# A change to a kernel

A Trainium2 kernel in Tile for eight cores. Each change is traced through the code before it is run; then its result is given, and at the end why.

## The reference

~~~python
import numpy as np
import jax
import jax.numpy as jnp
def _softmax(x, axis=-1):
    return jax.nn.softmax(x, axis=axis)
def _gelu(x):
    return jax.nn.gelu(x, approximate=True)
def _silu(x):
    return jax.nn.silu(x)
def _sigmoid(x):
    return jax.nn.sigmoid(x)
def _layernorm(x, axis=-1, eps=1e-05):
    m = jnp.mean(x, axis=axis, keepdims=True)
    v = jnp.var(x, axis=axis, keepdims=True)
    return (x - m) / jnp.sqrt(v + eps)
def _scatter_add(tgt, idx, src, axis=0):
    return tgt.at[idx].add(src)
def _segment_sum(src, seg, n):
    return jax.ops.segment_sum(src, seg, n)
kernel_name = 'mk_prb_d1_jaxref_r8_6be1d0'
def setup_float32(seed: int=0):
    np.random.seed(seed)
    _w = jnp.asarray
    def _L0_attn_setup():
        import jax, jax.numpy as jnp
        import numpy as np
        import math
        HIDDEN = 128
        HEADS = 16
        HEAD_DIM = HIDDEN // HEADS
        B, S = (2, 256)
        def _xavier(key, shape):
            fan_in, fan_out = (shape[1], shape[0])
            limit = math.sqrt(6.0 / (fan_in + fan_out))
            return jax.random.uniform(key, shape, jnp.float32, -limit, limit)
        key = jax.random.key(0)
        ks = jax.random.split(key, 5)
        x = jax.random.normal(ks[0], (B, S, HIDDEN), jnp.float32)
        Wq = _xavier(ks[1], (HIDDEN, HIDDEN))
        Wk = _xavier(ks[2], (HIDDEN, HIDDEN))
        Wv = _xavier(ks[3], (HIDDEN, HIDDEN))
        Wo = _xavier(ks[4], (HIDDEN, HIDDEN))
        bq = jnp.zeros((HIDDEN,), jnp.float32)
        bk = jnp.zeros((HIDDEN,), jnp.float32)
        bv = jnp.zeros((HIDDEN,), jnp.float32)
        bo = jnp.zeros((HIDDEN,), jnp.float32)
        return {'x': x, 'Wq': Wq, 'bq': bq, 'Wk': Wk, 'bk': bk, 'Wv': Wv, 'bv': bv, 'Wo': Wo, 'bo': bo}
    _L0_attn_in = _L0_attn_setup()
    def _L0_ffn_setup():
        import jax, jax.numpy as jnp
        import numpy as np
        key = jax.random.key(0)
        k1, k2, k3 = jax.random.split(key, 3)
        B, T, D, E = (4, 256, 128, 8)
        x = jax.random.normal(k1, (B, T, D), dtype=jnp.float32)
        gate_w = jax.random.normal(k2, (E, D), dtype=jnp.float32) * (1.0 / np.sqrt(D))
        bound = float(np.sqrt(6.0 / (D + D)))
        We = jax.random.uniform(k3, (E, D, D), dtype=jnp.float32, minval=-bound, maxval=bound)
        return {'x': x, 'gate_w': gate_w, 'We': We}
    _L0_ffn_in = _L0_ffn_setup()
    _d = {'L0_attn_x': _L0_attn_in['x'], 'L0_attn_Wq': _L0_attn_in['Wq'], 'L0_attn_bq': _L0_attn_in['bq'], 'L0_attn_Wk': _L0_attn_in['Wk'], 'L0_attn_bk': _L0_attn_in['bk'], 'L0_attn_Wv': _L0_attn_in['Wv'], 'L0_attn_bv': _L0_attn_in['bv'], 'L0_attn_Wo': _L0_attn_in['Wo'], 'L0_attn_bo': _L0_attn_in['bo'], 'L0_ffn_gate_w': _L0_ffn_in['gate_w'], 'L0_ffn_We': _L0_ffn_in['We']}
    _x0 = _d['L0_attn_x']
    _d['L0_attn_x'] = jax.random.normal(jax.random.fold_in(jax.random.key(0), 1), (32, 256, 128), dtype=_x0.dtype)
    del _x0
    return _d
def reference_float32(L0_attn_x, L0_attn_Wq, L0_attn_bq, L0_attn_Wk, L0_attn_bk, L0_attn_Wv, L0_attn_bv, L0_attn_Wo, L0_attn_bo, L0_ffn_gate_w, L0_ffn_We):
    def _L0_attn_ref(x, Wq, bq, Wk, bk, Wv, bv, Wo, bo):
        import jax, jax.numpy as jnp
        import numpy as np
        import math
        HIDDEN = 128
        HEADS = 16
        HEAD_DIM = HIDDEN // HEADS
        B, S = (2, 256)
        def _xavier(key, shape):
            fan_in, fan_out = (shape[1], shape[0])
            limit = math.sqrt(6.0 / (fan_in + fan_out))
            return jax.random.uniform(key, shape, jnp.float32, -limit, limit)
        b, s, d = x.shape
        h, hd = (HEADS, HEAD_DIM)
        q = (x @ Wq.T + bq).reshape(b, s, h, hd).transpose(0, 2, 1, 3)
        k = (x @ Wk.T + bk).reshape(b, s, h, hd).transpose(0, 2, 1, 3)
        v = (x @ Wv.T + bv).reshape(b, s, h, hd).transpose(0, 2, 1, 3)
        scores = jnp.einsum('bhqd,bhkd->bhqk', q, k) / math.sqrt(hd)
        causal = jnp.tril(jnp.ones((s, s), bool))
        scores = jnp.where(causal, scores, -jnp.inf)
        attn = jax.nn.softmax(scores, axis=-1)
        out = jnp.einsum('bhqk,bhkd->bhqd', attn, v)
        out = out.transpose(0, 2, 1, 3).reshape(b, s, d)
        return out @ Wo.T + bo
    def _L0_ffn_ref(x, gate_w, We):
        import jax, jax.numpy as jnp
        import numpy as np
        top_k = 2
        logits = jnp.einsum('btd,ed->bte', x, gate_w)
        top_val, top_idx = jax.lax.top_k(logits, top_k)
        top_w = jax.nn.softmax(top_val, axis=-1)
        y_all = jnp.einsum('btd,edm->btem', x, We)
        x_experts = jnp.take_along_axis(y_all, top_idx[..., None], axis=2)
        out = jnp.sum(x_experts * top_w[..., None], axis=2)
        return out
    x = L0_attn_x
    xn = _layernorm(x, axis=-1)
    x = x + _L0_attn_ref(xn, L0_attn_Wq, L0_attn_bq, L0_attn_Wk, L0_attn_bk, L0_attn_Wv, L0_attn_bv, L0_attn_Wo, L0_attn_bo) + _L0_ffn_ref(xn, L0_ffn_gate_w, L0_ffn_We)
    return x
_drawn_inputs = setup_float32
def setup_float32(seed=0):
    import zlib
    import numpy as np
    out = dict(_drawn_inputs(seed))
    spreads = {'L0_attn_bq': (0.0, 0.582),
     'L0_attn_bk': (0.0, 0.8),
     'L0_attn_bv': (0.0, 0.1),
     'L0_attn_bo': (0.0, 0.1)}
    factors = {}
    for name, (base, spread) in spreads.items():
        noise = np.random.default_rng([zlib.crc32(name.encode()), seed]).standard_normal(out[name].shape)
        drawn = base * np.exp(spread * noise) if base else spread * noise
        out[name] = jnp.asarray(drawn.astype(out[name].dtype))
    for name, factor in factors.items():
        out[name] = (out[name] * factor).astype(out[name].dtype)
    return out
def setup_inputs():
    return {k: jnp.asarray(v).astype(jnp.bfloat16) for k, v in setup_float32(0).items()}
def reference(**inputs):
    out = reference_float32(**{k: v.astype(jnp.float32) for k, v in inputs.items()})
    return jax.tree.map(lambda v: v.astype(jnp.bfloat16), out)
~~~

## The kernel

This version passes the check below.

~~~python
import numpy as np
import ml_dtypes
from concourse import mybir
import concourse.bass as bass
from concourse.libnrt import (
    PhysicalAddress,
    get_dma_mask_from_physical,
    logical_to_physical_core_id,
)
BF = mybir.dt.bfloat16
F32 = mybir.dt.float32
AF = mybir.ActivationFunctionType
OP = mybir.AluOpType
AX = mybir.AxisListType
NEG = -1e30
def input_shard_spec():
    return {"L0_attn_x": (("core_a", "core_b", "hbm"), None, None)}
def bc(ap, axis, n):
    ap = ap.unsqueeze(axis)
    shape = list(ap.shape)
    shape[axis] = n
    return ap.to_broadcast(shape)
def constants():
    p = np.arange(128)
    ident = np.eye(128)
    r = p % 32
    col = np.arange(128)
    maskl = (r[:, None] == (col % 32)[None, :]).astype(np.float64)
    nat = 2 * (r % 16) + r // 16
    maskr = np.where(nat[:, None] > nat[None, 0:32], NEG, 0.0)
    kmask = ((p[:, None] % 32) // 8 == np.arange(128)[None, :] // 32).astype(np.float64)
    vmask = (p[:, None] // 32 == np.arange(4)[None, :]).astype(np.float64)
    selbo = np.zeros((128, 128))
    selbo[8, :] = 1.0
    ones = np.ones((128, 128))
    parts = dict(ident=ident, maskl=maskl, maskr=maskr, kmask=kmask,
                 vmask=vmask, selbo=selbo, ones=ones)
    off, o = {}, 0
    for k, v in parts.items():
        off[k] = (o, o + v.shape[1])
        o += v.shape[1]
    blob = np.concatenate(list(parts.values()), axis=1).astype(ml_dtypes.bfloat16)
    return blob, off
CHUNKS = [[0, 4], [1, 3], [2, 5, 6, 7]]
PIECES = {0: [(0, 128)], 1: [(32, 32), (64, 64)], 2: [(64, 64)], 3: [(96, 32)]}
def kernel(tc, ins, outs):
    nc = tc.nc
    x = ins["L0_attn_x"]
    out = outs[0]
    blob, off = constants()
    blob_d = nc.inline_tensor(blob.view(np.uint8), name="cblob").bitcast(BF)
    NB = blob.shape[1]
    scale = float(1.0 / np.sqrt(8.0))
    nc.scalar.preload_act_table_set("natural_log_exp_and_others")
    wscr = nc.dram_tensor("wscr", [64, 128], BF)
    with tc.sbuf_pool(name="sb", bufs=1) as sb, tc.sbuf_pool(name="eb", bufs=6) as eb, \
            tc.psum_pool(name="ps", bufs=1) as ps:
        def T(shape, dt, name):
            return sb.tile(shape, dt, name=name)
        xt = T([128, 4, 2, 128], BF, "xt")
        cb = T([128, NB], BF, "cb")
        rows = T([9, 128], BF, "rows")
        w4 = T([128, 4, 128], BF, "w4")
        we = T([128, 8, 128], BF, "we")
        C = {k: cb[:, a:b] for k, (a, b) in off.items()}
        bcol = T([128, 4], BF, "bcol")
        def xload(b0, b1):
            nc.sync.dma_start(out=xt[:, b0:b1].rearrange("p b t d -> p b (t d)"),
                              in_=x[b0:b1].rearrange("b (p t) d -> p b (t d)", t=2))
        def wload(i, n):
            nc.sync.dma_start(out=w4[:, i], in_=ins["L0_attn_" + n][:, :])
        for i, n in enumerate(["bq", "bk"]):
            nc.gpsimd.dma_start(out=bcol[:, i:i + 1], in_=ins["L0_attn_" + n][:].unsqueeze(1))
        xload(0, 1)
        nc.sync.dma_start(out=cb[:], in_=blob_d[:, :])
        wload(1, "Wk")
        wload(0, "Wq")
        xload(1, 4)
        wload(2, "Wv")
        nc.sync.dma_start(out=rows[0:8, :], in_=ins["L0_ffn_gate_w"][:, :])
        wload(3, "Wo")
        nc.sync.dma_start(out=we[:], in_=ins["L0_ffn_We"][:, :, :].rearrange("e d m -> d e m"))
        nc.gpsimd.dma_start(out=bcol[:, 2:3], in_=ins["L0_attn_bv"][:].unsqueeze(1))
        nc.gpsimd.dma_start(out=rows[8:9, :], in_=ins["L0_attn_bo"][:].unsqueeze(0))
        SA = ps.tile([128, 3, 512], F32, name="SA")
        SB = ps.tile([128, 2, 512], F32, name="SB")
        AV = ps.tile([128, 2, 4, 4, 9], F32, name="AV")
        MI = ps.tile([128, 512], F32, name="MI")
        FV = ps.tile([128, 512], F32, name="FV")
        MIb = MI[:].bitcast(BF).rearrange("p (a b) -> p a b", b=128)
        FVb = FV[:].bitcast(BF).rearrange("p (a b) -> p a b", b=128)
        SBb = SB[:].rearrange("p a b -> p (a b)").bitcast(BF).rearrange("p (a b) -> p a b", b=128)
        stats = T([128, 8, 6], F32, "stats")
        mv = T([128, 8, 2], F32, "mv")
        lnv = T([128, 8], F32, "lnv")
        rstd = T([128, 8], F32, "rstd")
        epsc = T([128, 1], F32, "epsc")
        xn = T([128, 8, 128], BF, "xn")
        xT = T([128, 8, 128], BF, "xT")
        xnT = T([128, 4, 8, 2, 16], BF, "xnT")
        wT = T([128, 4, 128], BF, "wT")
        gT = T([128, 8], BF, "gT")
        bT = T([128, 4], F32, "bT")
        bqs = T([128, 1], F32, "bqs")
        bvb = T([128, 128], BF, "bvb")
        QT = T([128, 4, 256], BF, "QT")
        KT = T([128, 4, 8, 32], BF, "KT")
        Kz = T([128, 4, 8, 128], BF, "Kz")
        Vc = T([128, 4, 32, 9], BF, "Vc")
        Vx = T([128, 4, 32, 4, 9], BF, "Vx")
        vm = T([128, 4], F32, "vm")
        at = T([128, 4, 2, 128], BF, "at")
        attnT = T([128, 4, 256], BF, "attnT")
        rec = T([128, 4, 2, 16], F32, "rec")
        xc = T([128, 4, 256], F32, "xc")
        cbc = T([128, 128], F32, "cbc")
        wbt = T([128, 8, 8, 128], BF, "wbt")
        xs = T([128, 8, 8, 128], BF, "xs")
        yo = T([128, 4, 256], BF, "yo")
        recv = T([128, 8, 4, 256], BF, "recv")
        mm = nc.tensor.matmul
        def ln_stats(b):
            for t in range(2):
                nc.vector.bn_stats(stats[:, 2 * b + t], xt[:, b, t])
            for t in range(2):
                nc.vector.bn_aggr(mv[:, 2 * b + t], stats[:, 2 * b + t])
        def ln_rstd(b0, b1):
            s = slice(2 * b0, 2 * b1)
            nc.scalar.activation(lnv[:, s], mv[:, s, 1], AF.Ln, bias=epsc[:], scale=1.0)
            nc.scalar.activation(rstd[:, s], lnv[:, s], AF.Exp, scale=-0.5)
        def ln_xn(b):
            for i in (2 * b, 2 * b + 1):
                nc.vector.tensor_scalar(xn[:, i], xt[:, b, i % 2], mv[:, i, 0:1], rstd[:, i:i + 1],
                                        OP.subtract, OP.mult)
        def xTrans(b0, b1):
            n = 2 * (b1 - b0)
            for i in range(n):
                nc.tensor.transpose(FVb[:, i], xt[:, b0 + i // 2, i % 2], C["ident"])
            nc.scalar.activation(xT[:, 2 * b0:2 * b1], FVb[:, 0:n], AF.Copy)
        def xnTrans(b):
            for t in range(2):
                nc.tensor.transpose(MIb[:, t], xn[:, 2 * b + t], C["ident"])
            nc.vector.tensor_copy(xnT[:, b].rearrange("d k t p -> d t k p"),
                                  MIb[:, 0:2].rearrange("d t (k p) -> d t k p", p=16))
        def wtr(i, j):
            for k in range(i, j):
                nc.tensor.transpose(SBb[:, k], w4[:, k], C["ident"])
        def wev(i, j):
            nc.scalar.activation(wT[:, i:j], SBb[:, i:j], AF.Copy)
        def bias():
            nc.vector.tensor_copy(bT[:, 0:2], bcol[:, 0:2])
            nc.vector.tensor_scalar(bqs[:], bT[:, 0:1], scale, None, OP.mult)
        def wgate():
            nc.tensor.transpose(FVb[:, 7, 0:8], rows[0:8, :], C["ident"][0:8, 0:8])
            nc.vector.tensor_copy(gT[:], FVb[:, 7, 0:8])
        def qk(b, split=False):
            r = xnT[:, b].rearrange("d k t p -> d (k t p)")
            mm(MI[:, 256:512], lhsT=wT[:, 1], rhs=r, start=True, stop=True)
            mm(MI[:, 0:256], lhsT=wT[:, 0], rhs=r, start=True, stop=True)
            nc.vector.tensor_scalar(KT[:, b].rearrange("d k p -> d (k p)"), MI[:, 256:512],
                                    bT[:, 1:2], None, OP.add)
            nc.scalar.activation(QT[:, b], MI[:, 0:256], AF.Identity, bias=bqs[:], scale=scale)
            kz = Kz[:, b].rearrange("p k (j c) -> p k j c", j=4)
            km = C["kmask"].rearrange("p (j c) -> p j c", j=4)
            for ks in ([slice(0, 8, 4), slice(1, 4), slice(5, 8)] if split else [slice(0, 8)]):
                n = len(range(8)[ks])
                nc.vector.tensor_tensor(kz[:, ks], bc(KT[:, b, ks], 2, 4), bc(km, 1, n), OP.mult)
        def vproj(b):
            wv = wT[:, 2].rearrange("d (s j e) -> d j s e", s=4, j=4)
            for kb in range(8):
                l = xnT[:, b, kb].rearrange("d t p -> d (t p)")
                for j in range(4):
                    mm(MI[32 * j:32 * j + 32, 32 * kb:32 * kb + 32], lhsT=l, rhs=wv[:, j],
                       start=(kb == 0), stop=(kb == 7), skip_group_check=True)
            nc.vector.tensor_copy(Vc[:, b, :, 0:8], MI[:, 0:256].rearrange("p (a e) -> p a e", e=8))
            for j in range(4):
                nc.gpsimd.tensor_scalar(Vx[:, b, :, j], Vc[:, b], vm[:, j:j + 1], 1.0, OP.mult, OP.mult)
        def gates_mm():
            for i in range(8):
                mm(FV[:, 128 + 8 * i:136 + 8 * i], lhsT=xT[:, i], rhs=gT[:], start=(i == 0), stop=(i == 7),
                   skip_group_check=True)
            mm(FV[:, 192:200], lhsT=C["ones"], rhs=gT[:], start=False, stop=True, skip_group_check=True)
        def gates():
            z0 = T([128, 8, 8], F32, "z0")
            G = T([128, 8], F32, "G")
            nc.vector.tensor_copy(G[:], FV[:, 192:200])
            mg = T([128, 8, 8], F32, "mg")
            v1 = T([128, 8], F32, "v1")
            v2 = T([128, 8], F32, "v2")
            eq = T([128, 8, 8], F32, "eq")
            z2 = T([128, 8, 8], F32, "z2")
            sel = T([128, 8, 8], F32, "sel")
            ez = T([128, 8, 8], F32, "ez")
            sm = T([128, 8], F32, "sm")
            rs = T([128, 8], F32, "rs")
            wb = T([128, 8, 8], BF, "wb")
            V = nc.vector
            V.tensor_tensor(mg[:], bc(mv[:, :, 0], 2, 8), bc(G[:], 1, 8), OP.mult)
            V.tensor_tensor(z0[:], FV[:, 128:192].rearrange("p (a e) -> p a e", e=8), mg[:], OP.subtract)
            V.tensor_reduce(v1[:], z0[:], AX.X, OP.max)
            V.tensor_tensor(z0[:], z0[:], bc(v1[:], 2, 8), OP.subtract)
            V.tensor_scalar(eq[:], z0[:], 0.0, -3e38, OP.is_ge, OP.mult)
            V.tensor_tensor(z2[:], z0[:], eq[:], OP.add)
            V.tensor_reduce(v2[:], z2[:], AX.X, OP.max)
            V.tensor_tensor(sel[:], z0[:], bc(v2[:], 2, 8), OP.is_ge)
            V.tensor_tensor(z0[:], z0[:], bc(rstd[:], 2, 8), OP.mult)
            nc.scalar.activation(ez[:], z0[:], AF.Exp)
            V.tensor_tensor(ez[:], ez[:], sel[:], OP.mult)
            V.tensor_reduce(sm[:], ez[:], AX.X, OP.add)
            V.reciprocal(rs[:], sm[:])
            V.tensor_tensor(wb[:], ez[:], bc(rs[:], 2, 8), OP.mult)
            self_wb.append(wb)
        self_wb = []
        def wtrans():
            wb = self_wb[0]
            V = nc.vector
            nc.tensor.transpose(FVb[0:64, 6], wb[:].rearrange("p a e -> p (a e)"), C["ident"])
            wts = T([64, 128], BF, "wts")
            V.tensor_copy(wts[:], FVb[0:64, 6])
            nc.sync.dma_start(out=wscr[:, :], in_=wts[:])
            for h in range(4):
                nc.sync.dma_start(
                    out=wbt[:, 2 * h:2 * h + 2].rearrange("p a e q -> p (a e q)"),
                    in_=wscr[16 * h:16 * h + 16, :].rearrange("a q -> (a q)").partition_broadcast(128))
        def xscale(b):
            for i in (2 * b, 2 * b + 1):
                eng = nc.vector if i % 4 != 3 else nc.gpsimd
                eng.tensor_tensor(xs[:, i].rearrange("d e (k p) -> d e k p", p=16),
                                        bc(xnT[:, i // 2, :, i % 2], 1, 8),
                                        wbt[:, i].rearrange("d e (k p) -> d e k p", p=16), OP.mult)
        def resid():
            nc.vector.tensor_copy(bvb[:], bcol[:, 2:3].to_broadcast([128, 128]))
            mm(FV[:, 256:384], lhsT=bvb[:], rhs=wT[:, 3], start=True, stop=False)
            mm(FV[:, 256:384], lhsT=C["selbo"][0:9, :], rhs=rows[:], start=False, stop=True)
            nc.vector.tensor_copy(cbc[:], FV[:, 256:384])
            for b in range(4):
                nc.gpsimd.tensor_tensor(xc[:, b].rearrange("p (t d) -> p t d", t=2), xt[:, b],
                                        bc(cbc[:], 1, 2), OP.add)
        def fill_mm(g, chunks):
            st = (SA, SB)[g % 2]
            m = len(chunks)
            os_ = [0] * m
            depth = max(len(CHUNKS[c]) for (_, c, _) in chunks)
            for n in range(depth):
                for i, (b, c, s) in enumerate(chunks):
                    if n >= len(CHUNKS[c]):
                        continue
                    kb = CHUNKS[c][n]
                    W = 256 - 32 * kb
                    R = slice(32 * s, 32 * s + 32)
                    mm(st[:, i, os_[i]:os_[i] + W], lhsT=Kz[R, b, kb], rhs=QT[R, b, 32 * kb:256],
                       start=(n == 0), stop=False, skip_group_check=True)
                for i, (b, c, s) in enumerate(chunks):
                    if n >= len(CHUNKS[c]):
                        continue
                    R = slice(32 * s, 32 * s + 32)
                    mm(st[:, i, os_[i]:os_[i] + 32], lhsT=C["maskl"][R, :], rhs=C["maskr"][R, :],
                       start=False, stop=True, skip_group_check=True)
                    os_[i] += 256 - 32 * CHUNKS[c][n]
            return None
        def fill_exp(g, chunks, es):
            st = (SA, SB)[g % 2]
            m = len(chunks)
            es[g] = eb.tile([128, 3, 384], BF, name="e")
            nc.scalar.activation(es[g][:, 0:m], st[:, 0:m, 0:384], AF.Exp)
        def av(chunk, ei):
            b, c, s = chunk
            o = 0
            for kb in CHUNKS[c]:
                for qb in range(kb, 8):
                    p0 = 32 * (qb % 4)
                    q = o + 32 * (qb - kb)
                    mm(AV[p0:p0 + 32, qb // 4, s], lhsT=ei[:, q:q + 32], rhs=Vx[:, b, 4 * kb + s],
                       start=(s == 0 and kb == 0 and qb < 4), stop=False, skip_group_check=True)
                o += 256 - 32 * kb
        def norm(b):
            a = AV[:].rearrange("p t s j e -> p t (s j) e")
            nc.vector.reciprocal(rec[:, b], a[:, :, :, 8])
            for t in range(2):
                nc.vector.tensor_tensor(at[:, b, t].rearrange("p (h e) -> p h e", e=8), a[:, t, :, 0:8],
                                        bc(rec[:, b, t], 2, 8), OP.mult)
        def attnt(b):
            for t in range(2):
                nc.tensor.transpose(MIb[:, t], at[:, b, t], C["ident"])
            nc.vector.tensor_copy(attnT[:, b].rearrange("d (t k p) -> d k t p", t=2, p=16),
                                  MIb[:, 0:2].rearrange("d a (k t p) -> d (a k) t p", t=2, p=16))
        def ffn(b):
            for t in range(2):
                i = 2 * b + t
                o = FV[:, 256 + 128 * t:384 + 128 * t]
                for e in range(8):
                    mm(o, lhsT=xs[:, i, e], rhs=we[:, e], start=(t == 0 and e == 0), stop=False,
                       skip_group_check=True)
        def wo(b):
            for t in range(2):
                o = FV[:, 256 + 128 * t:384 + 128 * t]
                mm(o, lhsT=attnT[:, b, 128 * t:128 * t + 128], rhs=wT[:, 3],
                   start=False, stop=True, skip_group_check=True)
            nc.vector.tensor_tensor(yo[:, b], FV[:, 256:512], xc[:, b], OP.add)
        stream = [(b, c, s) for b in range(4) for c in range(3) for s in range(4)]
        fills, i = [], 0
        while i < 48:
            m = 3 if len(fills) % 2 == 0 else 2
            fills.append(stream[i:i + m])
            i += m
        es = {}
        hold = []
        left = [12] * 4
        done = []
        def flush():
            while hold:
                ch, ei = hold[0]
                if ch[0] > 0 and left[ch[0] - 1] == 0 and (ch[0] - 1) not in done:
                    return
                hold.pop(0)
                av(ch, ei)
                left[ch[0]] -= 1
        def finish_norm():
            for b in range(4):
                if left[b] == 0 and b not in done:
                    norm(b)
                    done.append(b)
        BG = {
            0: [lambda: xnTrans(1), lambda: (wgate(), gates_mm()), lambda: (ln_stats(2), ln_stats(3), ln_rstd(2, 4))],
            1: [lambda: qk(1), gates],
            2: [lambda: vproj(1)],
            3: [resid, lambda: (ln_xn(2), ln_xn(3)), wtrans],
            4: [lambda: xnTrans(2)],
            5: [lambda: qk(2)],
            6: [lambda: vproj(2)],
            7: [lambda: attnt(0)],
            8: [lambda: xnTrans(3)],
            9: [lambda: qk(3)],
            10: [lambda: vproj(3), lambda: xscale(0)],
            11: [lambda: xscale(1)],
            12: [lambda: attnt(1), lambda: ffn(0), lambda: xscale(2)],
            13: [lambda: wo(0), lambda: xscale(3)],
            14: [lambda: ffn(1), lambda: wo(1)],
            16: [lambda: ffn(2), lambda: attnt(2)],
            17: [lambda: wo(2)],
            18: [lambda: ffn(3)],
        }
        with tc.collective(replica_groups=[list(range(8))], shared_outs=[recv[:]], sems=4) as cc:
            with tc.manual_schedule():
                nc.vector.memset(epsc[:], 1e-5)
                nc.gpsimd.memset(Vc[:, :, :, 8:9], 1.0)
                ln_stats(0)
                ln_rstd(0, 1)
                xTrans(0, 1)
                wtr(0, 2)
                ln_xn(0)
                bias()
                nc.vector.tensor_copy(vm[:], C["vmask"])
                xnTrans(0)
                wev(0, 2)
                qk(0, True)
                xTrans(1, 4)
                ln_stats(1)
                fill_mm(0, fills[0])
                wtr(2, 4)
                wev(2, 4)
                ln_rstd(1, 2)
                ln_xn(1)
                vproj(0)
                for g, ch in enumerate(fills):
                    fill_exp(g, ch, es)
                    if g + 1 < len(fills):
                        fill_mm(g + 1, fills[g + 1])
                    finish_norm()
                    if g > 0:
                        hold.extend((c, es[g - 1][:, i]) for i, c in enumerate(fills[g - 1]))
                        flush()
                    for fn in BG.get(g, []):
                        fn()
                hold.extend((c, es[len(fills) - 1][:, i]) for i, c in enumerate(fills[-1]))
                flush()
                finish_norm()
                attnt(3)
                wo(3)
            ov = out[:, :, :].rearrange("(r b) (p t) d -> p r b (t d)", b=4, t=2)
            for arm in tc.SwitchCoreId([mybir.EngineType.Pool, mybir.EngineType.SP], n=256):
                rank = arm.logical % 8
                me = logical_to_physical_core_id(arm.logical, arm.node_id_4)
                base = arm.logical - rank
                root = logical_to_physical_core_id(base, arm.node_id_4)
                pa = PhysicalAddress.from_phys(root, node_id=arm.node_id_4)
                if rank == 0:
                    masks = [get_dma_mask_from_physical(
                        logical_to_physical_core_id(base + r, arm.node_id_4), root) for r in range(1, 8)]
                    total = sum(bin(m).count("1") for m in masks)
                    cc.wait_entry_barrier(synchronizes=[recv[:]])
                    for b in range(4):
                        nc.sync.dma_start(out=ov[:, 0, b], in_=yo[:, b])
                        cc.wait_inc(cc.sems[b], total, acquire=[recv[:, 1:8, b]])
                        nc.sync.dma_start(out=ov[:, 1:8, b], in_=recv[:, 1:8, b])
                else:
                    mask = get_dma_mask_from_physical(me, root)
                    for b in range(4):
                        cc.remote_dma(recv[:, rank, b], yo[:, b], remote_sem=cc.sems[b], pid=pa.pnc,
                                      routing_id=pa.rid, dma_engine_mask=mask)
~~~

## The check

Each version is built for the chip and then run in the instruction-level simulator with its race detector on. The run must end, and the outputs must be finite and agree with the reference within bounds. A version can fail by a data race, a semaphore race, a deadlock, NaN or inf, wrong values, a read of memory that it has not written, or a refusal by the build. The simulator fills memory that was never written with NaN and refuses most reads of bytes that still belong to an earlier tile. Tile gives a tile its slot at its first write; tiles of one tag take their slots in the order in which the code first writes them, while other ready work may be reordered; a deadlock over slots is found when the kernel is built. The race detector takes semaphore waits and drains, with what follows from them, as order. Queue order serves between TensorE's matmuls and transposes, except in the row-tile case below; on another engine it does not order a compute instruction's write after an earlier compute instruction's read, whatever the distance. It also counts as data races, when nothing orders them, two engines on one PSUM bank and 32-partition quadrant, reads included; two matmuls from different row tiles of one tiling mode into one bank and quadrant; and two Pool instructions in which different Q7 cores both read or both write the same 16 partitions, the cores being counted from each operand's start partition. A wait on an engine's compute instruction covers its earlier compute instructions. Most reads of SBUF or PSUM bytes last written under another tensor's name are refused, padding included.

## Change 1, to the kernel above

~~~diff
--- before.py
+++ after.py
@@ -100,6 +100,8 @@
         xnT = T([128, 4, 8, 2, 16], BF, "xnT")
         wT = T([128, 4, 128], BF, "wT")
         gT = T([128, 8], BF, "gT")
+        gc = T([128, 8], F32, "gc")
+        ghl = T([128, 16], BF, "ghl")
         bT = T([128, 4], F32, "bT")
         bqs = T([128, 1], F32, "bqs")
         bvb = T([128, 128], BF, "bvb")
@@ -145,14 +147,24 @@
         def wtr(i, j):
             for k in range(i, j):
                 nc.tensor.transpose(SBb[:, k], w4[:, k], C["ident"])
-        def wev(i, j):
-            nc.scalar.activation(wT[:, i:j], SBb[:, i:j], AF.Copy)
+        def wev(i, j, eng=None):
+            if eng is None:
+                nc.scalar.activation(wT[:, i:j], SBb[:, i:j], AF.Copy)
+            else:
+                eng.tensor_copy(wT[:, i:j], SBb[:, i:j])
+        def wotr():
+            nc.tensor.transpose(FVb[:, 0], w4[:, 3], C["ident"])
+            nc.vector.tensor_copy(wT[:, 3], FVb[:, 0])
         def bias():
             nc.vector.tensor_copy(bT[:, 0:2], bcol[:, 0:2])
             nc.vector.tensor_scalar(bqs[:], bT[:, 0:1], scale, None, OP.mult)
         def wgate():
             nc.tensor.transpose(FVb[:, 7, 0:8], rows[0:8, :], C["ident"][0:8, 0:8])
             nc.vector.tensor_copy(gT[:], FVb[:, 7, 0:8])
+            mm(FV[:, 472:480], lhsT=C["ones"], rhs=gT[:], start=True, stop=True, skip_group_check=True)
+            nc.vector.scalar_tensor_tensor(gc[:], FV[:, 472:480], -1.0 / 128.0, gT[:], OP.mult, OP.add)
+            nc.vector.tensor_copy(ghl[:, 0:8], gc[:])
+            nc.vector.tensor_tensor(ghl[:, 8:16], gc[:], ghl[:, 0:8], OP.subtract)
         def qk(b, split=False):
             r = xnT[:, b].rearrange("d k t p -> d (k t p)")
             mm(MI[:, 256:512], lhsT=wT[:, 1], rhs=r, start=True, stop=True)
@@ -174,37 +186,29 @@
                        start=(kb == 0), stop=(kb == 7), skip_group_check=True)
             nc.vector.tensor_copy(Vc[:, b, :, 0:8], MI[:, 0:256].rearrange("p (a e) -> p a e", e=8))
             for j in range(4):
-                nc.gpsimd.tensor_scalar(Vx[:, b, :, j], Vc[:, b], vm[:, j:j + 1], 1.0, OP.mult, OP.mult)
+                eng = nc.vector if (b == 0 and j < 2) else nc.gpsimd
+                eng.tensor_scalar(Vx[:, b, :, j], Vc[:, b], vm[:, j:j + 1], 1.0, OP.mult, OP.mult)
         def gates_mm():
             for i in range(8):
-                mm(FV[:, 128 + 8 * i:136 + 8 * i], lhsT=xT[:, i], rhs=gT[:], start=(i == 0), stop=(i == 7),
-                   skip_group_check=True)
-            mm(FV[:, 192:200], lhsT=C["ones"], rhs=gT[:], start=False, stop=True, skip_group_check=True)
+                for h in range(2):
+                    mm(FV[:, 384 + 8 * i:392 + 8 * i], lhsT=xT[:, i], rhs=ghl[:, 8 * h:8 * h + 8],
+                       start=(i == 0 and h == 0), stop=(h == 1), skip_group_check=True)
         def gates():
-            z0 = T([128, 8, 8], F32, "z0")
-            G = T([128, 8], F32, "G")
-            nc.vector.tensor_copy(G[:], FV[:, 192:200])
-            mg = T([128, 8, 8], F32, "mg")
-            v1 = T([128, 8], F32, "v1")
-            v2 = T([128, 8], F32, "v2")
-            eq = T([128, 8, 8], F32, "eq")
-            z2 = T([128, 8, 8], F32, "z2")
+            V = nc.vector
+            z = FV[:, 384:448].rearrange("p (a e) -> p a e", e=8)
+            top = T([128, 8, 8], F32, "top")
+            dz = T([128, 8, 8], F32, "dz")
             sel = T([128, 8, 8], F32, "sel")
             ez = T([128, 8, 8], F32, "ez")
             sm = T([128, 8], F32, "sm")
             rs = T([128, 8], F32, "rs")
             wb = T([128, 8, 8], BF, "wb")
-            V = nc.vector
-            V.tensor_tensor(mg[:], bc(mv[:, :, 0], 2, 8), bc(G[:], 1, 8), OP.mult)
-            V.tensor_tensor(z0[:], FV[:, 128:192].rearrange("p (a e) -> p a e", e=8), mg[:], OP.subtract)
-            V.tensor_reduce(v1[:], z0[:], AX.X, OP.max)
-            V.tensor_tensor(z0[:], z0[:], bc(v1[:], 2, 8), OP.subtract)
-            V.tensor_scalar(eq[:], z0[:], 0.0, -3e38, OP.is_ge, OP.mult)
-            V.tensor_tensor(z2[:], z0[:], eq[:], OP.add)
-            V.tensor_reduce(v2[:], z2[:], AX.X, OP.max)
-            V.tensor_tensor(sel[:], z0[:], bc(v2[:], 2, 8), OP.is_ge)
-            V.tensor_tensor(z0[:], z0[:], bc(rstd[:], 2, 8), OP.mult)
-            nc.scalar.activation(ez[:], z0[:], AF.Exp)
+            for i in range(8):
+                V.max(top[:, i], z[:, i])
+            V.tensor_tensor(dz[:], z, bc(top[:, :, 0], 2, 8), OP.subtract)
+            V.tensor_tensor(sel[:], z, bc(top[:, :, 1], 2, 8), OP.is_ge)
+            V.tensor_tensor(dz[:], dz[:], bc(rstd[:], 2, 8), OP.mult)
+            nc.scalar.activation(ez[:], dz[:], AF.Exp)
             V.tensor_tensor(ez[:], ez[:], sel[:], OP.mult)
             V.tensor_reduce(sm[:], ez[:], AX.X, OP.add)
             V.reciprocal(rs[:], sm[:])
@@ -284,8 +288,8 @@
                 nc.tensor.transpose(MIb[:, t], at[:, b, t], C["ident"])
             nc.vector.tensor_copy(attnT[:, b].rearrange("d (t k p) -> d k t p", t=2, p=16),
                                   MIb[:, 0:2].rearrange("d a (k t p) -> d (a k) t p", t=2, p=16))
-        def ffn(b):
-            for t in range(2):
+        def ffn(b, ts=(0, 1)):
+            for t in ts:
                 i = 2 * b + t
                 o = FV[:, 256 + 128 * t:384 + 128 * t]
                 for e in range(8):
@@ -321,55 +325,61 @@
                     norm(b)
                     done.append(b)
         BG = {
-            0: [lambda: xnTrans(1), lambda: (wgate(), gates_mm()), lambda: (ln_stats(2), ln_stats(3), ln_rstd(2, 4))],
-            1: [lambda: qk(1), gates],
-            2: [lambda: vproj(1)],
-            3: [resid, lambda: (ln_xn(2), ln_xn(3)), wtrans],
-            4: [lambda: xnTrans(2)],
-            5: [lambda: qk(2)],
-            6: [lambda: vproj(2)],
-            7: [lambda: attnt(0)],
-            8: [lambda: xnTrans(3)],
-            9: [lambda: qk(3)],
-            10: [lambda: vproj(3), lambda: xscale(0)],
-            11: [lambda: xscale(1)],
-            12: [lambda: attnt(1), lambda: ffn(0), lambda: xscale(2)],
-            13: [lambda: wo(0), lambda: xscale(3)],
-            14: [lambda: ffn(1), lambda: wo(1)],
-            16: [lambda: ffn(2), lambda: attnt(2)],
-            17: [lambda: wo(2)],
-            18: [lambda: ffn(3)],
+            0: [lambda: xnTrans(1), gates_mm, lambda: ln_xn(2), lambda: ln_xn(3)],
+            1: [lambda: qk(1)],
+            2: [gates],
+            3: [lambda: vproj(1), wotr],
+            4: [lambda: xnTrans(2), resid],
+            5: [lambda: qk(2), wtrans],
+            7: [lambda: vproj(2), lambda: attnt(0)],
+            9: [lambda: xnTrans(3), lambda: xscale(0)],
+            10: [lambda: qk(3), lambda: xscale(1)],
+            11: [lambda: ffn(0, (0,))],
+            12: [lambda: vproj(3), lambda: ffn(0, (1,)), lambda: xscale(2)],
+            13: [lambda: attnt(1), lambda: wo(0), lambda: xscale(3)],
+            14: [lambda: ffn(1, (0,))],
+            15: [lambda: ffn(1, (1,)), lambda: wo(1)],
+            16: [lambda: ffn(2, (0,))],
+            17: [lambda: attnt(2), lambda: ffn(2, (1,)), lambda: wo(2)],
+            18: [lambda: ffn(3, (0,))],
+            19: [lambda: ffn(3, (1,))],
         }
         with tc.collective(replica_groups=[list(range(8))], shared_outs=[recv[:]], sems=4) as cc:
-            with tc.manual_schedule():
+            with tc.manual_schedule(engines={mybir.EngineType.PE, mybir.EngineType.Activation}):
                 nc.vector.memset(epsc[:], 1e-5)
                 nc.gpsimd.memset(Vc[:, :, :, 8:9], 1.0)
                 ln_stats(0)
                 ln_rstd(0, 1)
+                ln_xn(0)
                 xTrans(0, 1)
                 wtr(0, 2)
-                ln_xn(0)
+                wev(0, 2)
                 bias()
-                nc.vector.tensor_copy(vm[:], C["vmask"])
                 xnTrans(0)
-                wev(0, 2)
                 qk(0, True)
                 xTrans(1, 4)
                 ln_stats(1)
+                wtr(2, 3)
+                wev(2, 3, nc.vector)
                 fill_mm(0, fills[0])
-                wtr(2, 4)
-                wev(2, 4)
                 ln_rstd(1, 2)
                 ln_xn(1)
+                wgate()
+                nc.vector.tensor_copy(vm[:], C["vmask"])
                 vproj(0)
                 for g, ch in enumerate(fills):
                     fill_exp(g, ch, es)
+                    if g == 0:
+                        ln_stats(2)
+                        ln_stats(3)
+                        ln_rstd(2, 4)
                     if g + 1 < len(fills):
                         fill_mm(g + 1, fills[g + 1])
                     finish_norm()
                     if g > 0:
                         hold.extend((c, es[g - 1][:, i]) for i, c in enumerate(fills[g - 1]))
-                        flush()
+                        if g >= 3:
+                            flush()
                     for fn in BG.get(g, []):
                         fn()
                 hold.extend((c, es[len(fills) - 1][:, i]) for i, c in enumerate(fills[-1]))
~~~

### Trace

1. The diff, hunk by hunk.
- New tiles `gc` [128,8] F32 and `ghl` [128,16] BF, in the bufs=1 pool.
- `wev` gains an engine argument. `wotr` transposes Wo into `FVb[:, 0]` and copies it to `wT[:, 3]`. `wgate` adds a ones-matmul into `FV[:, 472:480]`, then builds `gc` and a high/low bf16 split in `ghl`.
- `vproj` puts j=0,1 of batch 0 on the vector engine. `gates_mm` writes `FV[:, 384:448]` in two passes. `gates` uses `V.max` on PSUM and drops `z0, G, mg, v1, v2, eq, z2`.
- `ffn` takes `ts`.
- `BG` is rewritten, with keys up to 19. The prologue is reordered, `manual_schedule` names PE and Activation, and flushing is delayed to `g >= 3`.

2. FV layout. One `FVb` slot is 128 bf16, or 64 fp32 words. `xTrans(1, 4)` covers slots 0..5, words 0..383. The `wgate` transpose is slot 7, words 448..451 for 8 columns; its matmul is words 472..479. Gate logits are words 384..447, which is slot 6, later reused by `wtrans`. `resid` uses 256..383 and `wotr` 0..63. Does any live region get overwritten? `gates` (g=2) reads 384..447 before `wtrans` (g=5) writes them, a dependence on the same tile that Tile tracks. The `xT` copy in `xTrans` reads slots 0..5, disjoint from the `wgate` bytes, and Tile serialises engines by bank. No overlap bites.

3. Accumulation bits for `gates_mm`. The first matmul, i=0, h=0, has start=True and clears the bank's bits. For i=0, h=1 the bits are set, so it adds. For i=3, h=0 the columns 408..415 are clear, so it overwrites; h=1 adds. i=7 covers 440..447 likewise. TensorE work is in manual order and no FV transpose falls between them. The sum is xT·hi + xT·lo, as intended.

4. Is the new gate arithmetic equivalent? `gc` = gT - mean over d of gT, per expert, since the ones-matmul sums the partitions. Then x·gc = x·g - mean(x)·sum(g), the old `z0`. `top[:, i]` holds the eight sorted values; index 0 is v1 and index 1 is v2. `sel` is z >= v2, and `dz` = (z - v1)·rstd. The result agrees.

5. Operand legality. `scalar_tensor_tensor` has one PSUM input and SBUF `gT`. `tensor_tensor(dz, z, top...)` also has a single PSUM input. All of these inputs start at partition 0. `V.max` reads 8 fp32 values, exactly eight comparators' worth. `ghl` is bf16 in SBUF, and none of these instructions accumulates into it. The vector `Vx` write reads `vm`, copied just before `vproj(0)`. GpSimd is given no PSUM operand.

6. How many trips does the main loop make? `m = 3 if len(fills) % 2 == 0 else 2`. Cumulative chunks after g=0,1,2,...: 3, 5, 8, 10, 13, 15, 18, 20, 23, 25, 28, 30, 33, 35, 38, 40, 43, 45, 48. That is 19 fills, so g runs 0..18.

7. The last `BG` keys are `18: [lambda: ffn(3, (0,))]` and `19: [lambda: ffn(3, (1,))]`. The only use of the table is `BG.get(g, [])` inside that loop. Key 19 is therefore never fetched. After the loop the printed lines are `hold.extend`, `flush()`, `finish_norm()`, `attnt(3)`, `wo(3)`; none calls `ffn`. The eight matmuls for i=7, `FV[:, 384:512]`, are never issued. The old table held the whole of `ffn(3)` at key 18.

8. What does `wo(3)` then read? `ffn(3, (0,))` starts with t=0, e=0, start=True into 256..383, which clears the bits of the whole FV bank; per the Trainium skill's PSUM page, only bits go, over 2 KiB and the written quadrants. `wo(3)` for t=1 has start=False onto columns 384..511, whose bits are clear, so it overwrites. `yo[:, 3]` for t=1 becomes attention + residual with no expert term. All bytes are written and finite. Every core lacks the FFN on odd tokens of its fourth batch, a term as large as the activations.

9. Could an earlier class pre-empt this? First, the `e` slots, with six buffers. At g=1 and g=2 nothing is flushed. At g=3 es[0..2] are consumed, with es[3] just written and at most four live. At g=5 the single batch-1 chunk of fill 4 stays held until norm(0) at g=6. Then es[4], es[5] and es[6] are live. No slot cycle arises.

10. Producers before consumers. Batch 1 enters fill 4, issued at g=3, and `qk(1)` is at g=1. Batch 2 enters fill 9, issued at g=8, after `qk(2)` at g=5. Batch 3 enters fill 14, issued at g=13, after `qk(3)` at g=10. `vproj` 1, 2, 3 at g=3, 7, 12 precede their first AV at g=6, 11, 16 or later. Norms come at g=6, 11, 16, ahead of `attnt` at 7, 13, 17. `wotr` at g=3 precedes `resid` at 4; `wtrans` at 5 precedes `xscale(0)` at 9; `xnTrans(3)` at 9 precedes `xscale(3)` at 13. `ln_rstd(2, 4)` precedes `ln_xn(2)`. Nothing is read unwritten.

11. The split ffn groups on FV: g=11/12 then `wo(0)` at 13; 14/15 then `wo(1)`; 16/17 then `wo(2)`; no other FV writer falls inside. `ffn(1, (0,))` follows the `yo` read of `wo(0)`, on which Tile makes it wait. Batches 0 to 2 are complete.

12. Leaving DVE, Pool and SP out of `manual_schedule(engines=...)` hands their order to Tile. The internals of that argument are not printed, but the dependencies of every tile above are visible to Tile.

13. Weighing: the missing `ffn(3, (1,))` is certain on every schedule, and no race, slot cycle or illegal operand was found to come first. The forecast is finite but wrong output, in the odd tokens of each core's last batch.

Verdict before the run: it gives wrong values (chance of passing: 3 in 100).

### Result

The version gave wrong values.

~~~text
AssertionError: relative error 2.060246e-01 > 2e-2
assert 0.20602456097344765 < 0.02
~~~

## Trying a fix

Step 7 found it: with 19 fills, `BG.get(g, [])` never fetches key 19, so `ffn(3, (1,))` is never issued. The 2.060246e-01 against the 2e-2 bound fits one eighth of the tokens lacking their expert term. The call has to run before `wo(3)`; key 18 does that.

~~~diff
--- before.py
+++ after.py
@@ -342,6 +342,5 @@
             16: [lambda: ffn(2, (0,))],
             17: [lambda: attnt(2), lambda: ffn(2, (1,)), lambda: wo(2)],
-            18: [lambda: ffn(3, (0,))],
-            19: [lambda: ffn(3, (1,))],
+            18: [lambda: ffn(3, (0,)), lambda: ffn(3, (1,))],
         }
         with tc.collective(replica_groups=[list(range(8))], shared_outs=[recv[:]], sems=4) as cc:
~~~

Key 18 is the last value of `g`, so all sixteen matmuls of batch 3 are issued before `wo(3)` adds to them. Their inputs `xs[:, 6]` and `xs[:, 7]` come from `xscale(3)` at g=13, and only the first matmul has start=True. No tile or space is added. The old table also ran the whole of `ffn(3)` at 18. The remaining risk is a smaller numerical fault hidden under the large error. Chance of passing: 94 in 100.

The patched version passed the check.

The run confirms that the missing `ffn(3, (1,))` was the fault and that no second one stood behind it in the simulator; the patched version was not run on a chip. The patch cures it: the sixteen matmuls are all issued, and no ordering is written by hand. It gives up only batch 3's split over two trips. Putting `ffn(3, (1,))` after the loop, before `wo(3)`, would also serve.

## Why change 1 failed

The rule that decides is the code's own loop count: an entry of `BG` is emitted only if `g` takes its key, and `BG.get(g, [])` drops any other without an error. Before the change the highest key was 18, the last trip, and it held the whole of `ffn(3)`. A chip would run the same incomplete program and give wrong rows too (not run).

The trace in hindsight. The forecast was right, and by the real cause. Steps 6 and 7 decided it, and both hold on a recount; step 8 follows the cleared bits to the missing term.

Step 12 rests on the unprinted behaviour of `manual_schedule(engines=...)`. The patched version keeps that line, the gate arithmetic and `if g >= 3`, and it passed, so the simulator's check found no fault in them. The trace named no second fault.

To carry over. When a change spreads work over more keys of a table read by `.get(g, [])` in a loop, count the trips and check that every key is reached, since a missed one is dropped without an error.
